# A change to a kernel

A Trainium2 kernel in Tile for eight cores. Each change is traced through the code before it is run; then its result is given, and at the end why.

## The inputs

From the reference program:

~~~python
kernel_name = 'mk_prb_d1_jaxref_r4_eef77a'
_drawn_inputs = setup_float32
def setup_float32(seed: int=0):
    np.random.seed(seed)
    _w = jnp.asarray
    def _L0_attn_setup():
        import jax, jax.numpy as jnp
        import numpy as np
        B, T, D, H = (2, 512, 256, 16)
        DH = D // H
        ROPE_BASE = 10000.0
        def _rope(Xh, cos, sin):
            x0 = Xh[..., 0::2]
            x1 = Xh[..., 1::2]
            r0 = cos * x0 - sin * x1
            r1 = sin * x0 + cos * x1
            return jnp.stack((r0, r1), axis=-1).reshape(Xh.shape)
        key = jax.random.key(0)
        ks = jax.random.split(key, 5)
        s = 1.0 / np.sqrt(D)
        return {'X': jax.random.normal(ks[0], (B, T, D), dtype=jnp.float32), 'W_q': jax.random.normal(ks[1], (D, D), dtype=jnp.float32) * s, 'W_k': jax.random.normal(ks[2], (D, D), dtype=jnp.float32) * s, 'W_v': jax.random.normal(ks[3], (D, D), dtype=jnp.float32) * s, 'W_o': jax.random.normal(ks[4], (D, D), dtype=jnp.float32) * s}
    _L0_attn_in = _L0_attn_setup()
    def _L0_ffn_setup():
        import jax, jax.numpy as jnp
        import numpy as np
        FP8_E4M3_MAX = 448.0
        def fake_quant_fp8(t):
            amax = jnp.max(jnp.abs(t))
            scale = FP8_E4M3_MAX / jnp.maximum(amax, 1e-12)
            q = (t * scale).astype(jnp.float8_e4m3fn).astype(jnp.float32)
            return q / scale
        key = jax.random.key(0)
        k1, k2, k3 = jax.random.split(key, 3)
        d_in, d_out = (256, 256)
        x = jax.random.normal(k1, (4, 2048, d_in), dtype=jnp.float32)
        weight = jax.random.normal(k2, (d_out, d_in), dtype=jnp.float32) * (1.0 / np.sqrt(d_in))
        bias = jax.random.normal(k3, (d_out,), dtype=jnp.float32) * 0.01
        return {'x': x, 'weight': weight, 'bias': bias}
    _L0_ffn_in = _L0_ffn_setup()
    _d = {'L0_attn_X': _L0_attn_in['X'], 'L0_attn_W_q': _L0_attn_in['W_q'], 'L0_attn_W_k': _L0_attn_in['W_k'], 'L0_attn_W_v': _L0_attn_in['W_v'], 'L0_attn_W_o': _L0_attn_in['W_o'], 'L0_ffn_weight': _L0_ffn_in['weight'], 'L0_ffn_bias': _L0_ffn_in['bias']}
    _x0 = _d['L0_attn_X']
    _d['L0_attn_X'] = jax.random.normal(jax.random.fold_in(jax.random.key(0), 1), (8, 512, 256), dtype=_x0.dtype)
    del _x0
    return _d
def setup_float32(seed=0):
    import zlib
    import numpy as np
    out = dict(_drawn_inputs(seed))
    spreads = {}
    factors = {'L0_ffn_bias': 8.0}
    for name, (base, spread) in spreads.items():
        noise = np.random.default_rng([zlib.crc32(name.encode()), seed]).standard_normal(out[name].shape)
        drawn = base * np.exp(spread * noise) if base else spread * noise
        out[name] = jnp.asarray(drawn.astype(out[name].dtype))
    for name, factor in factors.items():
        out[name] = (out[name] * factor).astype(out[name].dtype)
    return out
def setup_inputs():
    return {k: jnp.asarray(v).astype(jnp.bfloat16) for k, v in setup_float32(0).items()}
~~~

## The kernel

This version passes the check below.

~~~python
import ml_dtypes
import numpy as np
import concourse.bass as bass
from concourse import mybir
from concourse.libnrt import PhysicalAddress, get_dma_mask_from_physical, logical_to_physical_core_id
BF = mybir.dt.bfloat16
F32 = mybir.dt.float32
I32 = mybir.dt.int32
ALU = mybir.AluOpType
ACT = mybir.ActivationFunctionType
AX = mybir.AxisListType
ENG = mybir.EngineType
P = 128
NH, DH, T, D = 16, 16, 512, 256
LN_EPS = 1e-5
FP8_MAX = 448.0
ROUND_MAGIC = 1.5 * 2.0**20
MIN_NORMAL = 2.0**-6
def input_shard_spec():
    return {"L0_attn_X": (("core_a", "core_b", "hbm"), None, None)}
def _constants():
    ident = np.eye(P, dtype=np.float32)
    spread = np.zeros((P, 256), np.float32)
    for h in range(8):
        for d in range(DH):
            spread[16 * h + d, 32 * h + d] = 1.0
            spread[16 * h + (d ^ 1), 32 * h + 16 + d] = 1.0
    theta = 10000.0 ** (-2.0 * np.arange(DH // 2, dtype=np.float64) / DH)
    ang = np.arange(T, dtype=np.float64)[None, :] * theta[:, None]
    cos, sin = np.cos(ang), np.sin(ang)
    table = np.zeros((P, T), np.float32)
    for h in range(4):
        for d in range(DH):
            table[32 * h + d] = cos[d // 2]
            table[32 * h + 16 + d] = sin[d // 2] * (-1.0 if d % 2 == 0 else 1.0)
    pairsum = np.zeros((P, P), np.float32)
    for r in range(P):
        for c in range(P):
            if r // 32 == c // 32 and r % 16 == c % 16:
                pairsum[r, c] = 1.0
    return np.concatenate([ident, spread, pairsum, table], axis=1).astype(ml_dtypes.bfloat16)
def _route_to_rank0(arm):
    rank = arm.logical % 8
    p0 = logical_to_physical_core_id(arm.logical - rank, arm.node_id_4, trn_type="TRN2")
    pa = PhysicalAddress.from_phys(p0, node_id=arm.node_id_4)
    return rank, pa, get_dma_mask_from_physical(arm.pa.phys, p0)
def _arrivals_at_rank0(arm):
    n = 0
    for r in range(1, 8):
        pr = logical_to_physical_core_id(arm.logical + r, arm.node_id_4, trn_type="TRN2")
        n += bin(get_dma_mask_from_physical(pr, arm.pa.phys)).count("1")
    return n
def kernel(tc, ins, outs):
    nc = tc.nc
    x_d, out_d = ins["L0_attn_X"], outs[0]
    consts_d = nc.inline_tensor(_constants(), name="kconsts")
    with (
        tc.sbuf_pool(name="sb", bufs=1) as sb,
        tc.sbuf_pool(name="wk", bufs=3) as wk,
        tc.psum_pool(name="pst", bufs=2) as pst,
        tc.psum_pool(name="pm", bufs=2) as pm,
        tc.psum_pool(name="po", bufs=2) as po,
    ):
        xs = sb.tile([P, 4, D], BF, name="xs")
        cst = sb.tile([P, 1024], BF, name="cst")
        wsb = {n: sb.tile([P, 2, D], BF, name=f"w_{n}") for n in ("q", "k", "v", "o", "f")}
        bias = sb.tile([1, D], BF, name="bias")
        src = {
            "q": ins["L0_attn_W_q"], "k": ins["L0_attn_W_k"], "v": ins["L0_attn_W_v"],
            "o": ins["L0_attn_W_o"], "f": ins["L0_ffn_weight"],
        }
        def load_w(eng, n):
            eng.dma_start(out=wsb[n][:], in_=src[n].rearrange("(a p) d -> p a d", p=P))
        nc.sync.dma_start(out=xs[:], in_=x_d[0].rearrange("(j p) d -> p j d", p=P))
        nc.scalar.dma_start(out=cst[:], in_=consts_d[:, :])
        load_w(nc.sync, "q")
        load_w(nc.scalar, "k")
        load_w(nc.sync, "v")
        load_w(nc.scalar, "f")
        load_w(nc.sync, "o")
        nc.sync.dma_start(out=bias[:], in_=ins["L0_ffn_bias"][:].unsqueeze(0))
        ident, spread = cst[:, 0:128], cst[:, 128:384]
        pairsum, table = cst[:, 384:512], cst[:, 512:1024]
        identf = sb.tile([P, P], F32, name="identf")
        ones1 = sb.tile([1, P], F32, name="ones1")
        ones1b = sb.tile([1, P], BF, name="ones1b")
        nc.gpsimd.memset(ones1[:], 1.0)
        nc.gpsimd.memset(ones1b[:], 1.0)
        nc.gpsimd.tensor_copy(identf[:], ident)
        st6 = sb.tile([P, 4, 6], F32, name="st6")
        mv = sb.tile([P, 4, 2], F32, name="mv")
        lnv = sb.tile([P, 4], F32, name="lnv")
        rstd = sb.tile([P, 4], F32, name="rstd")
        nmr = sb.tile([P, 4], F32, name="nmr")
        epst = sb.tile([P, 1], F32, name="epst")
        nc.gpsimd.memset(epst[:], LN_EPS)
        for j in range(4):
            nc.vector.bn_stats(st6[:, j, :], xs[:, j, :])
            nc.vector.bn_aggr(mv[:, j, :], st6[:, j, :])
        nc.scalar.activation(lnv[:], mv[:, :, 1], ACT.Ln, bias=epst[:])
        nc.scalar.activation(rstd[:], lnv[:], ACT.Exp, scale=-0.5)
        nc.vector.scalar_tensor_tensor(nmr[:], mv[:, :, 0], -1.0, rstd[:], ALU.mult, ALU.mult)
        xn = sb.tile([P, 4, D], BF, name="xn")
        for j in range(4):
            nc.vector.tensor_scalar(xn[:, j, :], xs[:, j, :], rstd[:, j : j + 1], nmr[:, j : j + 1], ALU.mult, ALU.add)
        def spread_weight(n):
            ps = pst.tile([P, 2, 512], F32, name="ps", tag="st")
            wt = sb.tile([P, 2, 512], BF, name=f"wt_{n}")
            for dt in range(2):
                for fo in range(2):
                    nc.tensor.matmul(
                        ps[:, dt, fo * 256 : fo * 256 + 256],
                        lhsT=wsb[n][:, fo, dt * 128 : dt * 128 + 128], rhs=spread, start=True, stop=True,
                    )
                (nc.scalar.copy if dt == 0 else nc.vector.tensor_copy)(wt[:, dt, :], ps[:, dt, :])
            return wt
        def flip_weight(w, n, copy):
            ps = pm.tile([P, 512], F32, name="ps", tag="m")
            wt = sb.tile([P, 2, 256], BF, name=f"wt_{n}")
            for dt in range(2):
                for fo in range(2):
                    nc.tensor.matmul(
                        ps[:, dt * 256 + fo * 128 : dt * 256 + fo * 128 + 128],
                        lhsT=w[:, fo, dt * 128 : dt * 128 + 128], rhs=ident, start=True, stop=True,
                    )
            copy(wt[:], ps[:].rearrange("p (a b) -> p a b", a=2))
            return wt
        wqT = spread_weight("q")
        wkT = spread_weight("k")
        xnT = sb.tile([P, 2, T], BF, name="xnT")
        psx = pst.tile([P, 2, 512], F32, name="ps", tag="st")
        for dt in range(2):
            for j in range(4):
                nc.tensor.matmul(
                    psx[:, dt, j * 128 : j * 128 + 128],
                    lhsT=xn[:, j, dt * 128 : dt * 128 + 128], rhs=ident, start=True, stop=True,
                )
            (nc.scalar.copy if dt == 0 else nc.vector.tensor_copy)(xnT[:, dt, :], psx[:, dt, :])
        qr, kd = [], []
        def project(g):
            ps = pst.tile([P, 2, 512], F32, name="ps", tag="st")
            for n, wt in ((1, wkT), (0, wqT)):
                for dt in range(2):
                    nc.tensor.matmul(
                        ps[:, n, :], lhsT=wt[:, dt, g * 128 : g * 128 + 128], rhs=xnT[:, dt, :],
                        start=dt == 0, stop=dt == 1,
                    )
            kc = wk.tile([P, 512], BF, name="kc")
            q_ = sb.tile([P, 512], BF, name=f"qr{g}")
            k_ = sb.tile([P, 512], BF, name=f"kd{g}")
            nc.vector.tensor_tensor(kc[:], ps[:, 1, :], table, ALU.mult)
            nc.vector.tensor_tensor(q_[:], ps[:, 0, :], table, ALU.mult)
            pk = pm.tile([P, 512], F32, name="ps", tag="m")
            nc.tensor.matmul(pk[:], lhsT=pairsum, rhs=kc[:], start=True, stop=True)
            nc.scalar.copy(k_[:], pk[:])
            qr.append(q_)
            kd.append(k_)
        va = sb.tile([P, 4, NH, 17], BF, name="va")
        def project_v():
            nc.gpsimd.memset(va[:, :, :, 16:17], 1.0)
            for jj in range(2):
                ps = pm.tile([P, 512], F32, name="ps", tag="m")
                for a in range(2):
                    j = 2 * jj + a
                    for dt in range(2):
                        nc.tensor.matmul(
                            ps[:, a * 256 : a * 256 + 256],
                            lhsT=xnT[:, dt, j * 128 : j * 128 + 128], rhs=wvT[:, dt, :],
                            start=dt == 0, stop=dt == 1,
                        )
                nc.vector.tensor_copy(
                    va[:, 2 * jj : 2 * jj + 2, :, 0:16],
                    ps[:].rearrange("p (a h d) -> p a h d", a=2, h=NH),
                )
        project(0)
        wvT = flip_weight(wsb["v"], "v", nc.vector.tensor_copy)
        project_v()
        xn32 = sb.tile([P, 4, D], F32, name="xn32")
        am = sb.tile([P, 2], F32, name="am")
        for j in range(4):
            nc.gpsimd.tensor_scalar(xn32[:, j, :], xs[:, j, :], rstd[:, j : j + 1], nmr[:, j : j + 1], ALU.mult, ALU.add)
        am1 = sb.tile([1, 2], F32, name="am1")
        amall = sb.tile([1, 8, 1], F32, name="amall")
        amg = sb.tile([1, 2], F32, name="amg")
        scl = sb.tile([P, 4], F32, name="scl")
        gath = [sb.tile([P, 8, D], BF, name=f"gath{j}") for j in range(4)]
        def local_amax():
            nc.vector.tensor_reduce(am[:, 0:1], xn32[:], AX.XY, ALU.max, apply_absolute_value=True)
            nc.vector.tensor_reduce(am[:, 1:2], wsb["f"][:], AX.XY, ALU.max, apply_absolute_value=True)
            pa = pm.tile([P, 512], F32, name="ps", tag="m")
            for c in range(2):
                nc.tensor.matmul(pa[0:1, c * 128 : c * 128 + 128], lhsT=am[:, c : c + 1], rhs=identf[:], start=True, stop=True)
            nc.vector.tensor_reduce(am1[:], pa[0:1, 0:256].rearrange("p (c n) -> p c n", c=2), AX.X, ALU.max)
        def scales():
            nc.vector.tensor_reduce(amg[:, 0:1], amall[:], AX.XY, ALU.max)
            nc.vector.tensor_copy(amg[:, 1:2], am1[:, 1:2])
            pa = pm.tile([P, 512], F32, name="ps", tag="m")
            nc.tensor.matmul(pa[:, 0:2], lhsT=ones1[:], rhs=amg[:], start=True, stop=True)
            nc.vector.tensor_scalar(scl[:, 0:2], pa[:, 0:2], 1e-12, 1.0 / FP8_MAX, ALU.max, ALU.mult)
            nc.vector.reciprocal(scl[:, 2:4], scl[:, 0:2])
            nc.vector.tensor_mul(scl[:, 0:1], scl[:, 0:1], scl[:, 1:2])
        def fp8_round(out, t, e, shape_f):
            nc.vector.tensor_single_scalar(e.bitcast(I32), t.bitcast(I32), 0x7F800000, op=ALU.bitwise_and)
            nc.vector.tensor_scalar(e, e, MIN_NORMAL, ROUND_MAGIC, ALU.max, ALU.mult)
            nc.vector.tensor_tensor(t, t, e, ALU.add)
            nc.vector.tensor_tensor(out, t, e, ALU.subtract)
        base = sb.tile([P, 4, D], F32, name="base")
        def ffn():
            wt32 = sb.tile([P, 2, D], F32, name="wt32")
            we = sb.tile([P, 2, D], F32, name="we")
            wq8 = sb.tile([P, 2, D], BF, name="wq8")
            xe = sb.tile([P, 4, D], F32, name="xe")
            xq8 = sb.tile([P, 4, D], BF, name="xq8")
            nc.gpsimd.tensor_scalar(wt32[:], wsb["f"][:], scl[:, 3:4], 1.0, ALU.mult, ALU.mult)
            nc.gpsimd.tensor_scalar(xn32[:], xn32[:], scl[:, 2:3], 1.0, ALU.mult, ALU.mult)
            fp8_round(wq8[:], wt32[:], we[:], None)
            fp8_round(xq8[:], xn32[:], xe[:], None)
            wfT = flip_weight(wq8, "f8", nc.vector.tensor_copy)
            xqT = sb.tile([P, 2, T], BF, name="xqT")
            for dt in range(2):
                ps = pm.tile([P, 512], F32, name="ps", tag="m")
                for j in range(4):
                    nc.tensor.matmul(
                        ps[:, j * 128 : j * 128 + 128],
                        lhsT=xq8[:, j, dt * 128 : dt * 128 + 128], rhs=ident, start=True, stop=True,
                    )
                nc.vector.tensor_copy(xqT[:, dt, :], ps[:])
            for j in range(4):
                pb = pm.tile([P, 512], F32, name="ps", tag="m")
                for dt in range(2):
                    nc.tensor.matmul(
                        pb[:, 0:256], lhsT=xqT[:, dt, j * 128 : j * 128 + 128], rhs=wfT[:, dt, :],
                        start=dt == 0, stop=dt == 1,
                    )
                nc.vector.scalar_tensor_tensor(base[:, j, :], pb[:, 0:256], scl[:, 0:1], xs[:, j, :], ALU.mult, ALU.add)
        def scores(phase, pair):
            w = 384 if phase < 3 else 512
            ps = pst.tile([P, 2, 512], F32, name="ps", tag="st")
            for a in range(2):
                h = 2 * pair + a
                g, r = h // 4, 32 * (h % 4)
                q_, k_ = qr[g][r : r + 32], kd[g][r : r + 32]
                def mm(c0, n, i, q0):
                    nc.tensor.matmul(
                        ps[:, a, c0 : c0 + n], lhsT=k_[:, i * 128 : i * 128 + 128], rhs=q_[:, q0 : q0 + n],
                        start=True, stop=True, tile_position=(r, 0),
                    )
                if phase == 1:
                    mm(0, 256, 0, 0)
                    mm(256, 128, 1, 128)
                else:
                    for i in range(phase + 1):
                        mm(i * 128, 128, i, phase * 128)
            pt = wk.tile([P, 2, 512], BF, name="pt", tag="pt")
            nc.scalar.activation(pt[:, :, 0:w], ps[:, :, 0:w], ACT.Exp, scale=0.25)
            if phase == 1:
                dg = pt[:, :, 0:512].rearrange("p a (b c) -> p a b c", b=2)[:, :, :, 0:128]
                pat = [[0, 2], [0, 2], [1, 128]]
            else:
                dg = pt[:, :, phase * 128 : phase * 128 + 128]
                pat = [[0, 2], [1, 128]]
            nc.gpsimd.affine_select(dg, dg, pat, ALU.is_ge, 0.0, base=0, channel_multiplier=-1)
            return pt
        def weigh(pt, phase, pair, acc):
            for a in range(2):
                h = 2 * pair + a
                def mm(j, c0, i):
                    nc.tensor.matmul(
                        acc[j][:, h * 17 : h * 17 + 17], lhsT=pt[:, a, c0 : c0 + 128], rhs=va[:, i, h, :],
                        start=i == 0, stop=i == j,
                    )
                if phase == 1:
                    mm(0, 0, 0)
                    mm(1, 128, 0)
                    mm(1, 256, 1)
                else:
                    for i in range(phase + 1):
                        mm(phase, i * 128, i)
        res = [sb.tile([P, D], BF, name=f"res{j}") for j in range(4)]
        def finish(j, acc):
            a = acc[j][:, 0:272].rearrange("p (h e) -> p h e", e=17)
            rs = wk.tile([P, NH, 1], F32, name="rs")
            on = wk.tile([P, NH, DH], BF, name="on")
            nc.vector.reciprocal(rs[:], a[:, :, 16:17])
            nc.vector.tensor_tensor(on[:], a[:, :, 0:16], rs[:].to_broadcast([P, NH, DH]), ALU.mult)
            onf = on[:].rearrange("p h e -> p (h e)")
            pt_ = pm.tile([P, 512], F32, name="ps", tag="m")
            for f in range(2):
                nc.tensor.matmul(pt_[:, f * 128 : f * 128 + 128], lhsT=onf[:, f * 128 : f * 128 + 128], rhs=ident, start=True, stop=True)
            ot = wk.tile([P, 2, 128], BF, name="ot")
            nc.vector.tensor_copy(ot[:], pt_[:, 0:256].rearrange("p (f q) -> p f q", f=2))
            pf = pm.tile([P, 512], F32, name="ps", tag="m")
            nc.tensor.matmul(pf[:, 0:256], lhsT=ones1b[:], rhs=bias[:], start=True, stop=False)
            for f in range(2):
                nc.tensor.matmul(pf[:, 0:256], lhsT=ot[:, f, :], rhs=woT[:, f, :], start=False, stop=f == 1)
            nc.vector.tensor_tensor(res[j][:], pf[:, 0:256], base[:, j, :], ALU.add)
        def emit(cc, j):
            for arm in tc.SwitchCoreId([ENG.Pool, ENG.SP], n=256):
                rank, pa, mask = _route_to_rank0(arm)
                if rank == 0:
                    cc.wait_entry_barrier(synchronizes=[gath[j][:]])
                    cc.wait_inc(cc.sems[j], _arrivals_at_rank0(arm), acquire=[gath[j][:]])
                    nc.sync.dma_start(out=out_d[0, 128 * j : 128 * j + 128, :], in_=res[j][:])
                    nc.sync.dma_start(
                        out=out_d[1:8, 128 * j : 128 * j + 128, :].rearrange("b p d -> p b d"),
                        in_=gath[j][:, 1:8, :],
                    )
                else:
                    cc.remote_dma(
                        gath[j][:, rank, :], res[j][:], remote_sem=cc.sems[j],
                        pid=pa.pnc, routing_id=pa.rid, dma_engine_mask=mask,
                    )
        local_amax()
        groups = [list(range(8))]
        with tc.collective(replica_groups=groups, shared_outs=[amall[:]] + [g[:] for g in gath], sems=5) as cc:
            inc = cc.remote_dma_broadcast_einops(amall[:], am1[:, 0:1], remote_sem=cc.sems[4], repeat="R p f -> S p R f")
            cc.wait_inc(cc.sems[4], inc, acquire=[amall[:]])
            acc = [po.tile([P, 512], F32, name="acc", tag="o") for _ in range(2)]
            for g in range(4):
                if g < 3:
                    project(g + 1)
                for pair in (2 * g, 2 * g + 1):
                    weigh(scores(1, pair), 1, pair, acc)
            woT = flip_weight(wsb["o"], "o", nc.vector.tensor_copy)
            scales()
            ffn()
            finish(0, acc)
            emit(cc, 0)
            finish(1, acc)
            emit(cc, 1)
            for j in (2, 3):
                acc = {j: po.tile([P, 512], F32, name="acc", tag="o")}
                for pair in range(8):
                    weigh(scores(j, pair), j, pair, acc)
                finish(j, acc)
                emit(cc, j)
~~~

## The check

Each version is built for the chip and then run in the instruction-level simulator with its race detector on. The run must end, and the outputs must be finite and agree with the reference within bounds. A version can fail by a data race, a semaphore race, a deadlock, NaN or inf, wrong values, a read of memory that it has not written, or a refusal by the build. The simulator fills memory that was never written with NaN and refuses most reads of bytes that still belong to an earlier tile. Tile gives a tile its slot at its first write; tiles of one tag take their slots in the order in which the code first writes them, while other ready work may be reordered; a deadlock over slots is found when the kernel is built. The race detector takes semaphore waits and drains, with what follows from them, as order. Queue order serves between TensorE's matmuls and transposes, except in the row-tile case below; on another engine it does not order a compute instruction's write after an earlier compute instruction's read, whatever the distance. It also counts as data races, when nothing orders them, two engines on one PSUM bank and 32-partition quadrant, reads included; two matmuls from different row tiles of one tiling mode into one bank and quadrant; and two Pool instructions in which different Q7 cores both read or both write the same 16 partitions, the cores being counted from each operand's start partition. A wait on an engine's compute instruction covers its earlier compute instructions. Most reads of SBUF or PSUM bytes last written under another tensor's name are refused, padding included.

## Change 1, to the kernel above

~~~diff
--- before.py
+++ after.py
@@ -60,6 +60,7 @@
         tc.psum_pool(name="pst", bufs=2) as pst,
         tc.psum_pool(name="pm", bufs=2) as pm,
         tc.psum_pool(name="po", bufs=2) as po,
+        tc.manual_schedule(engines={ENG.PE, ENG.Activation, ENG.DVE, ENG.Pool, ENG.SP}),
     ):
         xs = sb.tile([P, 4, D], BF, name="xs")
         cst = sb.tile([P, 1024], BF, name="cst")
@@ -71,48 +72,59 @@
         }
         def load_w(eng, n):
             eng.dma_start(out=wsb[n][:], in_=src[n].rearrange("(a p) d -> p a d", p=P))
-        nc.sync.dma_start(out=xs[:], in_=x_d[0].rearrange("(j p) d -> p j d", p=P))
-        nc.scalar.dma_start(out=cst[:], in_=consts_d[:, :])
-        load_w(nc.sync, "q")
+        def load_x(h):
+            nc.sync.dma_start(
+                out=xs[:, 2 * h : 2 * h + 2, :],
+                in_=x_d[0, 256 * h : 256 * h + 256, :].rearrange("(j p) d -> p j d", p=P),
+            )
+        load_x(0)
         load_w(nc.scalar, "k")
+        nc.sync.dma_start(out=cst[:, 0:512], in_=consts_d[:, 0:512])
+        load_w(nc.scalar, "q")
+        nc.sync.dma_start(out=cst[:, 512:1024], in_=consts_d[:, 512:1024])
+        load_x(1)
         load_w(nc.sync, "v")
-        load_w(nc.scalar, "f")
+        load_w(nc.sync, "f")
         load_w(nc.sync, "o")
         nc.sync.dma_start(out=bias[:], in_=ins["L0_ffn_bias"][:].unsqueeze(0))
+        nc.scalar.preload_act_table(ACT.Exp)
         ident, spread = cst[:, 0:128], cst[:, 128:384]
         pairsum, table = cst[:, 384:512], cst[:, 512:1024]
         identf = sb.tile([P, P], F32, name="identf")
         ones1 = sb.tile([1, P], F32, name="ones1")
         ones1b = sb.tile([1, P], BF, name="ones1b")
+        va = sb.tile([P, 4, NH, 17], BF, name="va")
         nc.gpsimd.memset(ones1[:], 1.0)
         nc.gpsimd.memset(ones1b[:], 1.0)
+        nc.gpsimd.memset(va[:, :, :, 16:17], 1.0)
         nc.gpsimd.tensor_copy(identf[:], ident)
         st6 = sb.tile([P, 4, 6], F32, name="st6")
         mv = sb.tile([P, 4, 2], F32, name="mv")
-        lnv = sb.tile([P, 4], F32, name="lnv")
         rstd = sb.tile([P, 4], F32, name="rstd")
         nmr = sb.tile([P, 4], F32, name="nmr")
-        epst = sb.tile([P, 1], F32, name="epst")
-        nc.gpsimd.memset(epst[:], LN_EPS)
-        for j in range(4):
-            nc.vector.bn_stats(st6[:, j, :], xs[:, j, :])
-            nc.vector.bn_aggr(mv[:, j, :], st6[:, j, :])
-        nc.scalar.activation(lnv[:], mv[:, :, 1], ACT.Ln, bias=epst[:])
-        nc.scalar.activation(rstd[:], lnv[:], ACT.Exp, scale=-0.5)
-        nc.vector.scalar_tensor_tensor(nmr[:], mv[:, :, 0], -1.0, rstd[:], ALU.mult, ALU.mult)
         xn = sb.tile([P, 4, D], BF, name="xn")
-        for j in range(4):
-            nc.vector.tensor_scalar(xn[:, j, :], xs[:, j, :], rstd[:, j : j + 1], nmr[:, j : j + 1], ALU.mult, ALU.add)
+        xn32 = sb.tile([P, 4, D], F32, name="xn32")
+        def layernorm(h):
+            js = slice(2 * h, 2 * h + 2)
+            for j in (2 * h, 2 * h + 1):
+                nc.vector.bn_stats(st6[:, j, :], xs[:, j, :])
+                nc.vector.bn_aggr(mv[:, j, :], st6[:, j, :])
+            nc.gpsimd.tensor_scalar(rstd[:, js], mv[:, js, 1], LN_EPS, -0.5, ALU.add, ALU.pow)
+            nc.vector.scalar_tensor_tensor(nmr[:, js], mv[:, js, 0], -1.0, rstd[:, js], ALU.mult, ALU.mult)
+            for j in (2 * h, 2 * h + 1):
+                nc.vector.tensor_scalar(xn[:, j, :], xs[:, j, :], rstd[:, j : j + 1], nmr[:, j : j + 1], ALU.mult, ALU.add)
+            for j in (2 * h, 2 * h + 1):
+                nc.gpsimd.tensor_scalar(xn32[:, j, :], xs[:, j, :], rstd[:, j : j + 1], nmr[:, j : j + 1], ALU.mult, ALU.add)
         def spread_weight(n):
-            ps = pst.tile([P, 2, 512], F32, name="ps", tag="st")
             wt = sb.tile([P, 2, 512], BF, name=f"wt_{n}")
             for dt in range(2):
+                ps = pst.tile([P, 2, 512], F32, name="ps", tag="st")
                 for fo in range(2):
                     nc.tensor.matmul(
-                        ps[:, dt, fo * 256 : fo * 256 + 256],
+                        ps[:, 0, fo * 256 : fo * 256 + 256],
                         lhsT=wsb[n][:, fo, dt * 128 : dt * 128 + 128], rhs=spread, start=True, stop=True,
                     )
-                (nc.scalar.copy if dt == 0 else nc.vector.tensor_copy)(wt[:, dt, :], ps[:, dt, :])
+                nc.scalar.copy(wt[:, dt, :], ps[:, 0, :])
             return wt
         def flip_weight(w, n, copy):
             ps = pm.tile([P, 512], F32, name="ps", tag="m")
@@ -125,68 +137,56 @@
                     )
             copy(wt[:], ps[:].rearrange("p (a b) -> p a b", a=2))
             return wt
-        wqT = spread_weight("q")
-        wkT = spread_weight("k")
         xnT = sb.tile([P, 2, T], BF, name="xnT")
-        psx = pst.tile([P, 2, 512], F32, name="ps", tag="st")
-        for dt in range(2):
-            for j in range(4):
-                nc.tensor.matmul(
-                    psx[:, dt, j * 128 : j * 128 + 128],
-                    lhsT=xn[:, j, dt * 128 : dt * 128 + 128], rhs=ident, start=True, stop=True,
-                )
-            (nc.scalar.copy if dt == 0 else nc.vector.tensor_copy)(xnT[:, dt, :], psx[:, dt, :])
-        qr, kd = [], []
-        def project(g):
-            ps = pst.tile([P, 2, 512], F32, name="ps", tag="st")
+        def flip_x(h):
+            ps = pm.tile([P, 2, 256], F32, name="ps", tag="m")
+            for a in range(2):
+                for dt in range(2):
+                    nc.tensor.matmul(
+                        ps[:, dt, a * 128 : a * 128 + 128],
+                        lhsT=xn[:, 2 * h + a, dt * 128 : dt * 128 + 128], rhs=ident, start=True, stop=True,
+                    )
+            nc.vector.tensor_copy(xnT[:, :, 256 * h : 256 * h + 256], ps[:])
+        qr = [sb.tile([P, T], BF, name=f"qr{g}") for g in range(4)]
+        kd = [sb.tile([P, T], BF, name=f"kd{g}") for g in range(4)]
+        def project(g, h, copy=None):
+            ts = slice(256 * h, 256 * h + 256)
+            ps = pm.tile([P, 2, 256], F32, name="ps", tag="m")
             for n, wt in ((1, wkT), (0, wqT)):
                 for dt in range(2):
                     nc.tensor.matmul(
-                        ps[:, n, :], lhsT=wt[:, dt, g * 128 : g * 128 + 128], rhs=xnT[:, dt, :],
+                        ps[:, n, :], lhsT=wt[:, dt, g * 128 : g * 128 + 128], rhs=xnT[:, dt, ts],
                         start=dt == 0, stop=dt == 1,
                     )
-            kc = wk.tile([P, 512], BF, name="kc")
-            q_ = sb.tile([P, 512], BF, name=f"qr{g}")
-            k_ = sb.tile([P, 512], BF, name=f"kd{g}")
-            nc.vector.tensor_tensor(kc[:], ps[:, 1, :], table, ALU.mult)
-            nc.vector.tensor_tensor(q_[:], ps[:, 0, :], table, ALU.mult)
+            kc = wk.tile([P, 256], BF, name="kc")
+            nc.vector.tensor_tensor(kc[:], ps[:, 1, :], table[:, ts], ALU.mult)
+            nc.vector.tensor_tensor(qr[g][:, ts], ps[:, 0, :], table[:, ts], ALU.mult)
             pk = pm.tile([P, 512], F32, name="ps", tag="m")
-            nc.tensor.matmul(pk[:], lhsT=pairsum, rhs=kc[:], start=True, stop=True)
-            nc.scalar.copy(k_[:], pk[:])
-            qr.append(q_)
-            kd.append(k_)
-        va = sb.tile([P, 4, NH, 17], BF, name="va")
-        def project_v():
-            nc.gpsimd.memset(va[:, :, :, 16:17], 1.0)
-            for jj in range(2):
-                ps = pm.tile([P, 512], F32, name="ps", tag="m")
-                for a in range(2):
-                    j = 2 * jj + a
-                    for dt in range(2):
-                        nc.tensor.matmul(
-                            ps[:, a * 256 : a * 256 + 256],
-                            lhsT=xnT[:, dt, j * 128 : j * 128 + 128], rhs=wvT[:, dt, :],
-                            start=dt == 0, stop=dt == 1,
-                        )
-                nc.vector.tensor_copy(
-                    va[:, 2 * jj : 2 * jj + 2, :, 0:16],
-                    ps[:].rearrange("p (a h d) -> p a h d", a=2, h=NH),
-                )
-        project(0)
-        wvT = flip_weight(wsb["v"], "v", nc.vector.tensor_copy)
-        project_v()
-        xn32 = sb.tile([P, 4, D], F32, name="xn32")
+            nc.tensor.matmul(pk[:, 0:256], lhsT=pairsum, rhs=kc[:], start=True, stop=True)
+            (copy or nc.vector.tensor_copy)(kd[g][:, ts], pk[:, 0:256])
+        def project_v(h):
+            ps = pm.tile([P, 512], F32, name="ps", tag="m")
+            for a in range(2):
+                j = 2 * h + a
+                for dt in range(2):
+                    nc.tensor.matmul(
+                        ps[:, a * 256 : a * 256 + 256],
+                        lhsT=xnT[:, dt, j * 128 : j * 128 + 128], rhs=wvT[:, dt, :],
+                        start=dt == 0, stop=dt == 1,
+                    )
+            nc.vector.tensor_copy(
+                va[:, 2 * h : 2 * h + 2, :, 0:16],
+                ps[:].rearrange("p (a h d) -> p a h d", a=2, h=NH),
+            )
         am = sb.tile([P, 2], F32, name="am")
-        for j in range(4):
-            nc.gpsimd.tensor_scalar(xn32[:, j, :], xs[:, j, :], rstd[:, j : j + 1], nmr[:, j : j + 1], ALU.mult, ALU.add)
         am1 = sb.tile([1, 2], F32, name="am1")
         amall = sb.tile([1, 8, 1], F32, name="amall")
         amg = sb.tile([1, 2], F32, name="amg")
         scl = sb.tile([P, 4], F32, name="scl")
         gath = [sb.tile([P, 8, D], BF, name=f"gath{j}") for j in range(4)]
         def local_amax():
+            nc.vector.tensor_reduce(am[:, 1:2], wsb["f"][:], AX.XY, ALU.max, apply_absolute_value=True)
             nc.vector.tensor_reduce(am[:, 0:1], xn32[:], AX.XY, ALU.max, apply_absolute_value=True)
-            nc.vector.tensor_reduce(am[:, 1:2], wsb["f"][:], AX.XY, ALU.max, apply_absolute_value=True)
             pa = pm.tile([P, 512], F32, name="ps", tag="m")
             for c in range(2):
                 nc.tensor.matmul(pa[0:1, c * 128 : c * 128 + 128], lhsT=am[:, c : c + 1], rhs=identf[:], start=True, stop=True)
@@ -199,69 +199,68 @@
             nc.vector.tensor_scalar(scl[:, 0:2], pa[:, 0:2], 1e-12, 1.0 / FP8_MAX, ALU.max, ALU.mult)
             nc.vector.reciprocal(scl[:, 2:4], scl[:, 0:2])
             nc.vector.tensor_mul(scl[:, 0:1], scl[:, 0:1], scl[:, 1:2])
-        def fp8_round(out, t, e, shape_f):
+        def fp8_round(out, t, e):
             nc.vector.tensor_single_scalar(e.bitcast(I32), t.bitcast(I32), 0x7F800000, op=ALU.bitwise_and)
             nc.vector.tensor_scalar(e, e, MIN_NORMAL, ROUND_MAGIC, ALU.max, ALU.mult)
             nc.vector.tensor_tensor(t, t, e, ALU.add)
             nc.vector.tensor_tensor(out, t, e, ALU.subtract)
         base = sb.tile([P, 4, D], F32, name="base")
-        def ffn():
-            wt32 = sb.tile([P, 2, D], F32, name="wt32")
-            we = sb.tile([P, 2, D], F32, name="we")
-            wq8 = sb.tile([P, 2, D], BF, name="wq8")
-            xe = sb.tile([P, 4, D], F32, name="xe")
-            xq8 = sb.tile([P, 4, D], BF, name="xq8")
+        wt32 = sb.tile([P, 2, D], F32, name="wt32")
+        we = sb.tile([P, 2, D], F32, name="we")
+        wq8 = sb.tile([P, 2, D], BF, name="wq8")
+        xe = sb.tile([P, 4, D], F32, name="xe")
+        xq8 = sb.tile([P, 4, D], BF, name="xq8")
+        xqT = sb.tile([P, 2, T], BF, name="xqT")
+        def scale_up():
             nc.gpsimd.tensor_scalar(wt32[:], wsb["f"][:], scl[:, 3:4], 1.0, ALU.mult, ALU.mult)
             nc.gpsimd.tensor_scalar(xn32[:], xn32[:], scl[:, 2:3], 1.0, ALU.mult, ALU.mult)
-            fp8_round(wq8[:], wt32[:], we[:], None)
-            fp8_round(xq8[:], xn32[:], xe[:], None)
-            wfT = flip_weight(wq8, "f8", nc.vector.tensor_copy)
-            xqT = sb.tile([P, 2, T], BF, name="xqT")
+        def flip_xq(dt):
+            ps = pm.tile([P, 512], F32, name="ps", tag="m")
+            for j in range(4):
+                nc.tensor.matmul(
+                    ps[:, j * 128 : j * 128 + 128],
+                    lhsT=xq8[:, j, dt * 128 : dt * 128 + 128], rhs=ident, start=True, stop=True,
+                )
+            nc.vector.tensor_copy(xqT[:, dt, :], ps[:])
+        def ffn(j):
+            pb = pm.tile([P, 512], F32, name="ps", tag="m")
             for dt in range(2):
-                ps = pm.tile([P, 512], F32, name="ps", tag="m")
-                for j in range(4):
-                    nc.tensor.matmul(
-                        ps[:, j * 128 : j * 128 + 128],
-                        lhsT=xq8[:, j, dt * 128 : dt * 128 + 128], rhs=ident, start=True, stop=True,
-                    )
-                nc.vector.tensor_copy(xqT[:, dt, :], ps[:])
-            for j in range(4):
-                pb = pm.tile([P, 512], F32, name="ps", tag="m")
-                for dt in range(2):
-                    nc.tensor.matmul(
-                        pb[:, 0:256], lhsT=xqT[:, dt, j * 128 : j * 128 + 128], rhs=wfT[:, dt, :],
-                        start=dt == 0, stop=dt == 1,
-                    )
-                nc.vector.scalar_tensor_tensor(base[:, j, :], pb[:, 0:256], scl[:, 0:1], xs[:, j, :], ALU.mult, ALU.add)
+                nc.tensor.matmul(
+                    pb[:, 0:256], lhsT=xqT[:, dt, j * 128 : j * 128 + 128], rhs=wfT[:, dt, :],
+                    start=dt == 0, stop=dt == 1,
+                )
+            nc.vector.scalar_tensor_tensor(base[:, j, :], pb[:, 0:256], scl[:, 0:1], xs[:, j, :], ALU.mult, ALU.add)
         def scores(phase, pair):
             w = 384 if phase < 3 else 512
             ps = pst.tile([P, 2, 512], F32, name="ps", tag="st")
-            for a in range(2):
-                h = 2 * pair + a
-                g, r = h // 4, 32 * (h % 4)
-                q_, k_ = qr[g][r : r + 32], kd[g][r : r + 32]
-                def mm(c0, n, i, q0):
-                    nc.tensor.matmul(
-                        ps[:, a, c0 : c0 + n], lhsT=k_[:, i * 128 : i * 128 + 128], rhs=q_[:, q0 : q0 + n],
-                        start=True, stop=True, tile_position=(r, 0),
-                    )
-                if phase == 1:
-                    mm(0, 256, 0, 0)
-                    mm(256, 128, 1, 128)
-                else:
-                    for i in range(phase + 1):
+            for i in range(2 if phase == 1 else phase + 1):
+                for a in range(2):
+                    h = 2 * pair + a
+                    g, r = h // 4, 32 * (h % 4)
+                    q_, k_ = qr[g][r : r + 32], kd[g][r : r + 32]
+                    def mm(c0, n, i, q0):
+                        nc.tensor.matmul(
+                            ps[:, a, c0 : c0 + n], lhsT=k_[:, i * 128 : i * 128 + 128], rhs=q_[:, q0 : q0 + n],
+                            start=True, stop=True, tile_position=(r, 0),
+                        )
+                    if phase == 1:
+                        mm(0, 256, 0, 0) if i == 0 else mm(256, 128, 1, 128)
+                    else:
                         mm(i * 128, 128, i, phase * 128)
-            pt = wk.tile([P, 2, 512], BF, name="pt", tag="pt")
-            nc.scalar.activation(pt[:, :, 0:w], ps[:, :, 0:w], ACT.Exp, scale=0.25)
+            pt = sb.tile([P, 2, w], BF, name=f"pt{phase}_{pair}")
+            nc.scalar.activation(pt[:], ps[:, :, 0:w], ACT.Exp, scale=0.25)
             if phase == 1:
-                dg = pt[:, :, 0:512].rearrange("p a (b c) -> p a b c", b=2)[:, :, :, 0:128]
-                pat = [[0, 2], [0, 2], [1, 128]]
+                for c in (0, 256):
+                    dg = pt[:, :, c : c + 128]
+                    nc.gpsimd.affine_select(dg, dg, [[0, 2], [1, 128]], ALU.is_ge, 0.0, base=0, channel_multiplier=-1)
             else:
                 dg = pt[:, :, phase * 128 : phase * 128 + 128]
-                pat = [[0, 2], [1, 128]]
-            nc.gpsimd.affine_select(dg, dg, pat, ALU.is_ge, 0.0, base=0, channel_multiplier=-1)
-            return pt
-        def weigh(pt, phase, pair, acc):
+                nc.gpsimd.affine_select(dg, dg, [[0, 2], [1, 128]], ALU.is_ge, 0.0, base=0, channel_multiplier=-1)
+            pts[phase, pair] = pt
+        pts = {}
+        acc = {}
+        def weigh(phase, pair):
+            pt = pts[phase, pair]
             for a in range(2):
                 h = 2 * pair + a
                 def mm(j, c0, i):
@@ -276,14 +275,17 @@
                 else:
                     for i in range(phase + 1):
                         mm(phase, i * 128, i)
+        def new_acc(j):
+            acc[j] = po.tile([P, 512], F32, name="acc", tag="o")
         res = [sb.tile([P, D], BF, name=f"res{j}") for j in range(4)]
-        def finish(j, acc):
+        on = [sb.tile([P, NH, DH], BF, name=f"on{j}") for j in range(4)]
+        def normalise(j):
             a = acc[j][:, 0:272].rearrange("p (h e) -> p h e", e=17)
             rs = wk.tile([P, NH, 1], F32, name="rs")
-            on = wk.tile([P, NH, DH], BF, name="on")
             nc.vector.reciprocal(rs[:], a[:, :, 16:17])
-            nc.vector.tensor_tensor(on[:], a[:, :, 0:16], rs[:].to_broadcast([P, NH, DH]), ALU.mult)
-            onf = on[:].rearrange("p h e -> p (h e)")
+            nc.vector.tensor_tensor(on[j][:], a[:, :, 0:16], rs[:].to_broadcast([P, NH, DH]), ALU.mult)
+        def finish(j):
+            onf = on[j][:].rearrange("p h e -> p (h e)")
             pt_ = pm.tile([P, 512], F32, name="ps", tag="m")
             for f in range(2):
                 nc.tensor.matmul(pt_[:, f * 128 : f * 128 + 128], lhsT=onf[:, f * 128 : f * 128 + 128], rhs=ident, start=True, stop=True)
@@ -294,43 +296,121 @@
             for f in range(2):
                 nc.tensor.matmul(pf[:, 0:256], lhsT=ot[:, f, :], rhs=woT[:, f, :], start=False, stop=f == 1)
             nc.vector.tensor_tensor(res[j][:], pf[:, 0:256], base[:, j, :], ALU.add)
-        def emit(cc, j):
+        def send(cc, js):
+            for arm in tc.SwitchCoreId([ENG.Pool], n=256):
+                rank, pa, mask = _route_to_rank0(arm)
+                if rank != 0:
+                    for j in js:
+                        cc.remote_dma(
+                            gath[j][:, rank, :], res[j][:], remote_sem=cc.sems[j],
+                            pid=pa.pnc, routing_id=pa.rid, dma_engine_mask=mask,
+                        )
+        def collect(cc, js):
             for arm in tc.SwitchCoreId([ENG.Pool, ENG.SP], n=256):
                 rank, pa, mask = _route_to_rank0(arm)
                 if rank == 0:
-                    cc.wait_entry_barrier(synchronizes=[gath[j][:]])
-                    cc.wait_inc(cc.sems[j], _arrivals_at_rank0(arm), acquire=[gath[j][:]])
-                    nc.sync.dma_start(out=out_d[0, 128 * j : 128 * j + 128, :], in_=res[j][:])
-                    nc.sync.dma_start(
-                        out=out_d[1:8, 128 * j : 128 * j + 128, :].rearrange("b p d -> p b d"),
-                        in_=gath[j][:, 1:8, :],
-                    )
-                else:
-                    cc.remote_dma(
-                        gath[j][:, rank, :], res[j][:], remote_sem=cc.sems[j],
-                        pid=pa.pnc, routing_id=pa.rid, dma_engine_mask=mask,
-                    )
+                    for j in js:
+                        nc.sync.dma_start(out=out_d[0, 128 * j : 128 * j + 128, :], in_=res[j][:])
+                    for j in js:
+                        cc.wait_entry_barrier(synchronizes=[gath[j][:]])
+                        cc.wait_inc(cc.sems[j], _arrivals_at_rank0(arm), acquire=[gath[j][:]])
+                        nc.sync.dma_start(
+                            out=out_d[1:8, 128 * j : 128 * j + 128, :].rearrange("b p d -> p b d"),
+                            in_=gath[j][:, 1:8, :],
+                        )
+        layernorm(0)
+        wkT = spread_weight("k")
+        wqT = spread_weight("q")
+        flip_x(0)
+        project(0, 0, nc.scalar.copy)
+        wvT = flip_weight(wsb["v"], "v", nc.scalar.copy)
+        project(1, 0)
+        scores(1, 0)
+        scores(1, 1)
+        layernorm(1)
+        project(2, 0)
+        scores(1, 2)
+        scores(1, 3)
+        flip_x(1)
+        project(3, 0)
         local_amax()
         groups = [list(range(8))]
         with tc.collective(replica_groups=groups, shared_outs=[amall[:]] + [g[:] for g in gath], sems=5) as cc:
             inc = cc.remote_dma_broadcast_einops(amall[:], am1[:, 0:1], remote_sem=cc.sems[4], repeat="R p f -> S p R f")
+            scores(1, 4)
+            scores(1, 5)
+            project(0, 1)
+            project_v(0)
+            new_acc(0)
+            new_acc(1)
+            scores(1, 6)
+            weigh(1, 0)
+            weigh(1, 1)
+            scores(1, 7)
+            weigh(1, 2)
+            project(1, 1)
+            scores(2, 0)
+            weigh(1, 3)
+            project_v(1)
+            scores(2, 1)
+            weigh(1, 4)
+            weigh(1, 5)
+            project(2, 1)
+            scores(2, 2)
+            weigh(1, 6)
+            weigh(1, 7)
+            normalise(0)
+            normalise(1)
+            new_acc(2)
+            new_acc(3)
+            scores(2, 3)
             cc.wait_inc(cc.sems[4], inc, acquire=[amall[:]])
-            acc = [po.tile([P, 512], F32, name="acc", tag="o") for _ in range(2)]
-            for g in range(4):
-                if g < 3:
-                    project(g + 1)
-                for pair in (2 * g, 2 * g + 1):
-                    weigh(scores(1, pair), 1, pair, acc)
+            project(3, 1)
+            scales()
+            scale_up()
+            weigh(2, 0)
+            scores(2, 4)
+            fp8_round(wq8[:], wt32[:], we[:])
+            wfT = flip_weight(wq8, "f8", nc.vector.tensor_copy)
+            weigh(2, 1)
+            scores(2, 5)
+            fp8_round(xq8[:, 0:2], xn32[:, 0:2], xe[:, 0:2])
+            weigh(2, 2)
+            scores(2, 6)
+            fp8_round(xq8[:, 2:4], xn32[:, 2:4], xe[:, 2:4])
+            weigh(2, 3)
+            scores(2, 7)
+            weigh(2, 4)
+            weigh(2, 5)
+            scores(3, 0)
+            flip_xq(0)
+            flip_xq(1)
             woT = flip_weight(wsb["o"], "o", nc.vector.tensor_copy)
-            scales()
-            ffn()
-            finish(0, acc)
-            emit(cc, 0)
-            finish(1, acc)
-            emit(cc, 1)
-            for j in (2, 3):
-                acc = {j: po.tile([P, 512], F32, name="acc", tag="o")}
-                for pair in range(8):
-                    weigh(scores(j, pair), j, pair, acc)
-                finish(j, acc)
-                emit(cc, j)
+            weigh(2, 6)
+            weigh(2, 7)
+            normalise(2)
+            scores(3, 1)
+            ffn(0)
+            finish(0)
+            weigh(3, 0)
+            scores(3, 2)
+            ffn(1)
+            finish(1)
+            weigh(3, 1)
+            scores(3, 3)
+            ffn(2)
+            finish(2)
+            weigh(3, 2)
+            scores(3, 4)
+            send(cc, (0, 1, 2))
+            ffn(3)
+            weigh(3, 3)
+            for pair in (5, 6, 7):
+                scores(3, pair)
+                weigh(3, pair - 1)
+            collect(cc, (0, 1, 2))
+            weigh(3, 7)
+            normalise(3)
+            finish(3)
+            send(cc, (3,))
+            collect(cc, (3,))
~~~

### Trace

1. Hunks in order.
 - `tc.manual_schedule(engines={...})` covers the five engines.
 - Loads: `xs` in two row halves, `cst` in two column halves, `f` moved to SP; `preload_act_table(ACT.Exp)` added.
 - `va` and its ones memset move up. `layernorm(h)` works by halves with `ALU.pow` on Pool; `lnv` and `epst` go.
 - `spread_weight` takes one `st` tile per `dt`; `flip_x` and `project_v(h)` take one `m` bank per half, `project(g, h)` two.
 - `local_amax` swaps two reduces; `fp8_round` loses an argument; `ffn` splits into `scale_up`, `flip_xq`, `ffn(j)`.
 - `scores` swaps its loops and writes a separate `pt{phase}_{pair}` in `sb`; `affine_select` in phase 1 is split.
 - `finish` splits into `normalise` and `finish`; `on{j}` live in `sb`.
 - `emit` splits into `send` (Pool) and `collect` (Pool, SP).
 - The body becomes a hand-written interleaving.

2. Loads. `load_x(1)` takes rows 256..511 into `xs[:, 2:4, :]`, with `(j p)` giving j=2, p=128; the destination is [128, 2, 256]. `layernorm(0)` reads only `xs[:, 0:2]`, written by `load_x(0)`. `identf` reads `cst[:, 0:128]` from the first half, and `table` is the second half. All bytes are covered.

3. `layernorm`. For h=0, `js` = 0:2. `mv[:, js, 1]` is [128, 2], and (var + 1e-5)^-0.5 goes to `rstd[:, js]`, which is what Exp(-0.5·Ln) gave. Is the Pool operand legal? Both tensors are F32 in SBUF, so no PSUM is touched. Whether Pool implements `pow` the Trainium skill does not say; that remains a residual build risk. `nmr`, `xn` and `xn32` then read columns 0 and 1 only. Every Pool operand starts at partition 0, so Q7 cores stay on their own partitions. DVE and Pool exchange through SBUF with semaphores from Tile.

4. PSUM space. `st` is [128, 2, 512] F32, two banks, twice: 4 banks. `m` is one bank twice ([128, 2, 256] F32 is 2048 bytes): 2. `o`: 2. The total is 8, as before.
 SBUF growth: `pt` phases 1 and 2 take 8·2·384·2 = 12288 bytes each, phase 3 takes 16384, giving 40960. The gathers take 16384, `qr` and `kd` 8192, and the rest roughly 50 KiB, so about 115 KiB against about 208 KiB usable.

5. `project` in one bank. The order is n=1 dt=0 (start), dt=1, then n=0 dt=0 (start), dt=1. Does the second start spoil the first group? The PSUM page says start clears the bits and not the data, and the n=1 group has finished accumulating. It does not. Can DVE read `ps[:, 1, :]` while TensorE writes `ps[:, 0, :]` in that bank? The `kc` multiply follows all four matmuls in program order, and Tile's dependencies are per bank, so it waits for the last one. `flip_x` and `project_v` likewise finish all matmuls before the copy, and their accumulation groups are closed one after another.

6. `scores` with swapped loops. For pair 0, a=0 is row tile 0 and a=1 is row tile 32. They alternate, so could two row tiles meet in one bank? `ps[:, a, ...]` is 512 F32 per a, exactly 2 KiB, so a=0 and a=1 sit in different banks. Within a bank the row tile is constant. The next tile in the same slot, say pair 2 after pair 0, waits for the Exp that read it, and that Exp waited for the matmuls. No collision.
 Phase 1: i=0 writes columns 0:256, i=1 writes 256:384; Exp reads 0:384, all written. Phase 2 writes 3·128 = 384, phase 3 writes 512.

7. Mask. `pt` for phase 1 holds key tile 0 by queries 0..255, then key tile 1 by queries 128..255. Diagonal blocks are at c=0 and c=256, 256+128 = 384 = w. The split selects match the old pattern `(b c)` with b=2 at strides of 256. For phase 2, columns 256:384 are the diagonal; for phase 3, 384:512.

8. Are heads' projections written before the scores that read them? `g = h // 4`, so pairs 0,1 use g=0, pairs 2,3 g=1, 4,5 g=2, 6,7 g=3.
 - `scores(1, 0..1)` follow `project(0,0)`; `(1,2..3)` follow `project(1,0)`; `(1,4..5)` follow `project(2,0)`; `(1,6..7)` follow `project(3,0)`. They need columns 0..255 only.
 - `scores(2,0)` needs half 1 of g=0: `project(0,1)` is earlier. `(2,2)` follows `project(1,1)`; `(2,4)` follows `project(2,1)`; `(2,6)` follows `project(3,1)`.
 - Half 1 projections follow `flip_x(1)`, which follows `layernorm(1)`.
 - `weigh(1, ·)` reads `va[:, 0:2]` after `project_v(0)`; `weigh(2, 0)` reads i=2 after `project_v(1)`. Column 16 comes from the early memset.

9. Slots under a fixed order. Each engine follows the text, so a cycle requires a tile to need a slot whose release is written later. `o`: acc0 and acc1 are first written in `weigh(1, 0)`; acc2 in `weigh(2, 0)`, after `normalise(0)` and `normalise(1)`; acc3 in `weigh(3, 0)`, after `normalise(2)`. At most two are live. `m`: every helper consumes its tile before returning; `finish` copies `pt_` to `ot` before `pf`. `st`: consumed inside `scores` or `spread_weight`. `rs` and `kc` finish within their helpers. Text order is always a feasible order, so no cycle forms.

10. Accumulation in `weigh`. Groups for one head run consecutively within their acc bank: `mm(1,128,0)` starts, `mm(1,256,1)` adds. `mm(0,0,0)` is in another bank. A later head's start clears bits over the bank, with the earlier head already complete. Interleaved `scores` and `ffn` use other banks.

11. Quantisation. `local_amax` needs all of `xn32`; `layernorm(1)` precedes it. `scales()` follows `wait_inc(cc.sems[4], ...)`. `scale_up` rewrites `xn32` after the reduce. `fp8_round` on `[:, 0:2]` and `[:, 2:4]` covers four row tiles before `flip_xq(0)`, and `wfT` is made from `wq8` first. `ffn(j)` precedes `finish(j)` for each j, and `woT` is made before `finish(0)`.

12. Cross-core. `send(0,1,2)` follows `finish(2)`; each j keeps its own `cc.sems[j]`, so no increment for one j meets another's wait. Rank 0's arm of `send` is empty. In `collect`, rank 0 blocks for arrivals, and every peer's sends stand earlier than its own `collect`, needing nothing further from rank 0. Does the block strand local work? The selects for `scores(3, 7)` are issued before `collect`, so `weigh(3, 7)` can go on. `wait_entry_barrier` and the `acquire` still precede each read of `gath[j]`. The amax wait stands after the broadcast on every core, so it is met. How a one-engine `SwitchCoreId` arranges its arms is not printed.

13. Weighing. No race, missing write, slot cycle or wrong index was found. Residual risks are build-level: `pow` on Pool, `preload_act_table`, and core switches under the manual schedule. The riskiest new access is the alternating row tiles in `scores`, closed by `ps[:, a, c0 : c0 + n]` giving each row tile its own bank. The forecast is a pass.

Verdict before the run: it passes the check (chance of passing: 80 in 100).

### Result

The version was refused by the build.

~~~text
AssertionError: tensor_scalar on nc.gpsimd: op0=add and op1=pow must each be one of bypass, add, subtract, mult, max, min, is_equal, is_gt, is_ge, is_le, is_lt, the Pool engine's TENSOR_SCALAR op set (neuron-cc: NCC_IXCG966 "Instruction engine check failed (Pool)"; a bit-vector op pair is a Vector-engine-only form there, NCC_IBIR766). not_equal and the bit-vector ops run on nc.vector.tensor_scalar; divide, pow, mod and abs_max on neither engine's tensor_scalar
~~~

## Trying a fix

The assertion says that a `tensor_scalar` on `nc.gpsimd` has `op0=add` and `op1=pow`, that `pow` is outside the Pool op set, and that neither engine's `tensor_scalar` takes it. Only one printed line has this pair: the `rstd[:, js]` line in `layernorm(h)`, which change 1 put in place of `Ln` and `Exp` on ScalarE. Step 3 named this risk but left it open. The first call, `layernorm(0)`, already builds the instruction, so the build stops there. The other Pool `tensor_scalar` calls use `mult` with `add` or `mult`, which are listed. A repair must supply (var + 1e-5)^-0.5 per half without `pow` in a `tensor_scalar`. Moving the line to `nc.vector` would be refused too. The earlier `Ln` and `Exp` pair passed the check, and it works on `js` columns.

~~~diff
--- before.py
+++ after.py
@@ -98,7 +98,10 @@
         nc.gpsimd.memset(ones1b[:], 1.0)
         nc.gpsimd.memset(va[:, :, :, 16:17], 1.0)
+        epst = sb.tile([P, 1], F32, name="epst")
+        nc.gpsimd.memset(epst[:], LN_EPS)
         nc.gpsimd.tensor_copy(identf[:], ident)
         st6 = sb.tile([P, 4, 6], F32, name="st6")
         mv = sb.tile([P, 4, 2], F32, name="mv")
+        lnv = sb.tile([P, 4], F32, name="lnv")
         rstd = sb.tile([P, 4], F32, name="rstd")
         nmr = sb.tile([P, 4], F32, name="nmr")
@@ -110,5 +113,6 @@
                 nc.vector.bn_stats(st6[:, j, :], xs[:, j, :])
                 nc.vector.bn_aggr(mv[:, j, :], st6[:, j, :])
-            nc.gpsimd.tensor_scalar(rstd[:, js], mv[:, js, 1], LN_EPS, -0.5, ALU.add, ALU.pow)
+            nc.scalar.activation(lnv[:, js], mv[:, js, 1], ACT.Ln, bias=epst[:])
+            nc.scalar.activation(rstd[:, js], lnv[:, js], ACT.Exp, scale=-0.5)
             nc.vector.scalar_tensor_tensor(nmr[:, js], mv[:, js, 0], -1.0, rstd[:, js], ALU.mult, ALU.mult)
             for j in (2 * h, 2 * h + 1):
~~~

No `pow` remains, and both activations are the forms of the passing kernel, cut to two columns. ScalarE now stands between `bn_aggr` and `nmr`, but every producer is earlier in the text, so the fixed order gains no cycle. `lnv` and `epst` take few bytes in `sb`. The build stopped early, so later parts are untested: the one-engine `SwitchCoreId`, and the collective under the manual schedule. Those carry most of the remaining risk. Chance of passing: 76 in 100.

The patched version passed the check.

The run confirms that, with `pow` gone, the build accepts the version and the whole check passes, though it was not run on a chip. The patch cures the fault and keeps the halves. It gives up the move of this power from ScalarE to Pool. `preload_act_table(ACT.Exp)` stays, though `Ln` now runs first; no run shows which set it loads, and the patch's two hunks were not tested apart.

## Why change 1 failed

The rule comes from the builder's assertion: both ops of a Pool `tensor_scalar` are checked against a fixed list, and the message names only the ops, not the dtype, memory or start partition of the operands. Before the change, this power was two ScalarE activations, which that list does not cover, and that protected the lines.

On a chip. The build refuses this version, so no program exists and nothing reaches a chip.

The trace in hindsight. Step 3 reached the deciding line but closed it with "that remains a residual build risk", and step 13 listed `pow` among several risks and forecast a pass. The check went to dtype, memory and start partition, and the op itself was left open. The printed code gave a warning: every other Pool `tensor_scalar` uses only `ALU.mult` and `ALU.add`, and the original kernel spent two ScalarE activations on this same power. The one new op on a new engine deserved to outweigh the many closed steps.

Two reasons are also unsound. Step 9's "Text order is always a feasible order" is too broad, since a fixed order can itself ask for a slot released later; only its slot count supports the claim. Step 12 says rank 0 "blocks for arrivals", yet `cc.wait_inc` by default executes nothing and makes later accesses of `gath[j]` wait. The patched version keeps both places, and it passed.

To carry over. When a change moves arithmetic to Pool's `tensor_scalar`, check each ALU op as well as the operands: bypass, add, subtract, mult, max, min and the listed comparisons are accepted. `not_equal` and the bit-vector ops must go to Vector, and `tensor_scalar` takes `divide`, `pow`, `mod` and `abs_max` on neither Pool nor Vector.
